# A change to a kernel

A Trainium2 kernel in raw Bass. Each change is traced through the code before it is run; then its result is given, and at the end why.

## The inputs

The reference program's inputs, by name, type and shape:

~~~text
x: float32 [1024, 768]
src: int32 [16384]
dst: int32 [16384]
L0_gnn_W1: float32 [768, 6144]
L0_gnn_a_src1: float32 [8, 768]
L0_gnn_a_dst1: float32 [8, 768]
L0_gnn_b1: float32 [6144]
L0_gnn_W2: float32 [6144, 768]
L0_gnn_a_src2: float32 [1, 768]
L0_gnn_a_dst2: float32 [1, 768]
L0_gnn_b2: float32 [768]
L1_gnn_W: float32 [768, 768]
L1_gnn_b: float32 [768]
~~~

## The kernel

This version passes the check below. Parts that the changes do not touch are left out, as marked.

~~~python
from contextlib import ExitStack
import concourse.bass as bass
from concourse import mybir
P = 128
F32 = mybir.dt.float32
F32R = mybir.dt.float32r
F16 = mybir.dt.float16
BF16 = mybir.dt.bfloat16
I32 = mybir.dt.int32
U16 = mybir.dt.uint16
ALU = mybir.AluOpType
ACT = mybir.ActivationFunctionType
# ... lines 13 to 18 left out
START = 16
# ... lines 20 to 26 left out
def startup(nc, env):
# ... lines 28 to 30 left out
    H = a_s1.shape[0]
    NT, KT = N // P, D // P
    HALF = N // 2
# ... lines 34 to 41 left out
    with ExitStack() as ctx:
        def sb(name, shape, dt):
            return ctx.enter_context(nc.sbuf_tensor(name, shape, dt))
        sem = Sems(nc, ctx)
# ... lines 46 to 123 left out
        def low_digit(dve, g, b):
            dve.wait_ge(s_high, g * NT + (b + 1 + START))
            dve.scalar_tensor_tensor(out=digits[:, b, 0:HALF], in0=digits[:, b, HALF:N], scalar=float(DIGIT),
                                     in1=packed[:, b, :], op0=ALU.mult, op1=ALU.add).then_inc(s_low, 1)
        def add_counts(dve, g, b):
            dve.wait_ge(s_low, g * NT + (b + 1 + START))
            dve.wait_ge(s_add, g * NT + (b + 1 - NT + START))
            dve.tensor_tensor(ct[:, b, :], ct[:, b, :], digits[:, b, :], ALU.add).then_inc(s_add, 1)
        def keep_mask(eng, t):
# ... lines 133 to 136 left out
            else:
                eng.tensor_scalar(mask[:, t, :], turned, -FAR, FAR, ALU.mult, ALU.add).then_inc(s_mk[1], 1)
        @block.sync
        def _(sp):
# ... lines 141 to 144 left out
            for s in (*s_a, *s_w):
                sp.sem_inc(s, START)
            with sp.Fori(0, NG) as g:
                for i in range(HG):
                    h = sp.snap(g * HG + i)
                    sp.wait_ge(s_v, g * (2 * KT * HG) + (2 * KT * (i - HG + 1) + START))
                    sp.sem_inc(s_turn, 1)
                    sp.dma_start(arow[:, i, 0, :], a_s1[bass.ds(h, 1), :].to_broadcast([P, D])).then_inc(s_a[i], 16)
                    sp.dma_start(arow[:, i, 1, :], a_d1[bass.ds(h, 1), :].to_broadcast([P, D])).then_inc(s_a[i], 16)
                    for k in range(KT):
                        sp.wait_ge(s_v, g * (2 * KT * HG) + (2 * KT * (i - 1) + 2 * (k + 1) + START))
                        sp.sem_inc(s_turn, 1)
# ... lines 157 to 167 left out
        def _(pool):
# ... lines 169 to 178 left out
            pool.sem_inc(s_xlo, START)
# ... lines 180 to 186 left out
        def _(dve):
# ... lines 188 to 197 left out
            dve.tensor_scalar(edge_f[:, 2, :], edge_i[:, 0, :], -float(DIGIT + 1), 1.0, ALU.mult,
                              ALU.add).then_inc(s_prep, 1)
            dve.wait_ge(s_iota, 3)
            dve.wait_ge(s_prep, 5)
            for s in (s_hot, s_v, s_vc, s_low, s_add, s_ln, s_bank):
                dve.sem_inc(s, START)
            dve.wait_ge(s_x, 16)
            def w_sum(g, i, q):
# ... lines 206 to 211 left out
                dve.tensor_tensor_reduce(junk[:, q % 2, :], wv[:, k, :], arow[:, i, sd, :], 1.0, 0.0,
                                         ALU.mult, ALU.add, vsum[:, q:q + 1]).then_inc(s_v, 1)
# ... lines 214 to 218 left out
            def ln_step(g, n):
# ... lines 220 to 229 left out
                elif n < 3 * HG:
# ... lines 231 to 233 left out
                    dve.sem_inc(s_lnturn, 1)
                    ins = dve.bn_aggr(mv[:, i, :], stats[:, i, :, :].rearrange("p a b -> p (a b)"))
                else:
# ... lines 237 to 241 left out
                    elif m == 1:
                        ins = dve.tensor_scalar(c[0], mv[:, :, 1:2].rearrange("p t o -> p (t o)"), EPS_LN, None,
                                                ALU.add)
# ... lines 245 to 249 left out
                    elif m == 4:
                        ins = dve.tensor_tensor(c[4], c[1], c[3], ALU.add)
# ... lines 252 to 256 left out
            with dve.Fori(0, NG) as g:
                c0 = dve.snap(g * CG)
# ... lines 259 to 304 left out
        def _(act):
            for s in (s_bfree, s_high, s_xhi, s_root, s_xn, s_xr):
                act.sem_inc(s, START)
            act.wait_ge(s_iota, 1)
            with act.Fori(0, NG) as g:
# ... lines 310 to 316 left out
                act.sem_inc(s_xturn, 1)
# ... lines 318 to 321 left out
                for i in range(HG):
                    tile = bass.ds(g * HG + i, 1)
                    act.wait_ge(s_xn, g * HG + (i + 1 + START))
                    act.sem_inc(s_xturn, 1)
                    act.activation(xt[:, tile, :], xt[:, tile, :], ACT.Relu, scale=root[:, 5, i:i + 1])\
                        .then_inc(s_xr, 1)
                for i in range(HG):
                    tile = bass.ds(g * HG + i, 1)
                    act.wait_ge(s_xr, g * HG + (i + 1 + START))
                    act.sem_inc(s_xturn, 1)
# ... lines 332 to 344 left out
        def _(pe):
            pe.sem_inc(s_used, START)
# ... lines 347 to 390 left out
                turned = psum[:, t % 6, :].bitcast(BF16)
                for s in range(NT):
                    if t == 0:
                        pe.wait_ge(s_near, s + 1)
                    mm = pe.transpose(turned[:, s * P:(s + 1) * P], near[:, s, t * P:(t + 1) * P], ident_b[:])
                mm.then_inc(s_mp, 1)
def rstd_steps(dve, mv, root, s_ln, done, s_root, roots=1, cols=slice(None)):
    r = [root[:, i, cols] for i in range(6)]
    dve.wait_ge(s_ln, done)
    dve.tensor_scalar(r[0], mv[:, cols, 1:2].rearrange("p t o -> p (t o)"), EPS_LN, None, ALU.add).then_inc(s_ln, 1)
    dve.wait_ge(s_root, roots)
    dve.reciprocal(r[2], r[1]).then_inc(s_ln, 1)
    dve.wait_ge(s_ln, done + 2)
    dve.tensor_tensor(r[3], r[0], r[2], ALU.mult).then_inc(s_ln, 1)
    dve.wait_ge(s_ln, done + 3)
    dve.scalar_tensor_tensor(out=r[4], in0=r[1], scalar=1.0, in1=r[3], op0=ALU.mult, op1=ALU.add).then_inc(s_ln, 1)
    dve.wait_ge(s_ln, done + 4)
    dve.tensor_scalar(r[3], r[4], 0.5, None, ALU.mult).then_inc(s_ln, 1)
    dve.wait_ge(s_ln, done + 5)
    dve.reciprocal(r[5], r[3]).then_inc(s_ln, 1)
    return done + 6
def heads(nc, env):
    W1, W2, b1c = env["W1"], env["W2"], env["b1c"]
    xh, xl, ct, lc, lc02 = (env[k] for k in ("xh", "xl", "ct", "lc", "lc02"))
    logit_rows, mask_dram, ab_dram, h2_dram = (env[k] for k in ("logit_rows", "mask_dram", "ab_dram", "h2_dram"))
    D = W2.shape[1]
    H = W1.shape[1] // D
    N = ct.shape[2]
    NT, KT = N // P, D // P
    HALF = N // 2
    DT = HALF // P
    S = START
    with ExitStack() as ctx:
        def sb(name, shape, dt):
            return ctx.enter_context(nc.sbuf_tensor(name, shape, dt))
        sem = Sems(nc, ctx)
        h2ps = ctx.enter_context(nc.psum_tensor("h2ps", [P, 6, 512], F32))
        bank = [ctx.enter_context(nc.psum_tensor(f"bank{i}", [P, 512], F32)) for i in range(2)]
        ph = [sb(f"p_high{i}", [P, NT, HALF], F16) for i in range(2)]
        pl = [sb(f"p_low{i}", [P, NT, HALF], F16) for i in range(2)]
        zh = sb("z_high", [P, KT, HALF], F32R)
        zl = sb("z_low", [P, KT, HALF], F32R)
        w1r = sb("w1_raw", [P, 2, KT, P], F32)
        w1h = sb("w1_high", [P, 2, KT, P], F32R)
        w1l = sb("w1_low", [P, 2, KT, P], F32R)
        w2r = sb("w2_raw", [P, 2, D], F32)
        w2h = sb("w2_high", [P, 2, D], F32R)
        w2l = sb("w2_low", [P, 2, D], F32R)
        hh = sb("h_high", [P, 3, HALF], F32R)
        hl = sb("h_low", [P, 3, HALF], F32R)
        work = sb("work", [P, 6, HALF], F32)
        zt, ut, et = (work[:, 2 * i:2 * i + 2, :] for i in range(3))
        ab_rows = [sb(f"ab_rows{i}", [P, 2, HALF], F32) for i in range(2)]
        as_row = sb("as_row", [P, N], F32)
        mask = sb("mask_half", [P, DT, N], BF16)
        ta = sb("ta", [P, 2, HALF], F32)
        tb = sb("tb", [P, 2, HALF], F32)
        psums = sb("p_sums", [P, 2, HALF], F32)
        rden = sb("rden", [P, HALF], F32)
        den = sb("den", [P, HALF], F32)
        junk = sb("junk_m", [P, 2, N], BF16)
        top = sb("top", [P, 4, DT], F32)
        ab = [sb(f"ab{i}", [P, 2, DT], F32) for i in range(2)]
        b1u = [sb(f"b1u{i}", [P, KT], F32) for i in range(2)]
        ones = sb("ones", [P, P], F32)
        m_ones = sem("ones_made")
        m_mask = sem("mask_half_loaded")
        m_as = sem("as_row_loaded")
        m_top = sem("maxima_taken")
        m_sp = sem("sp_waits_over")
        m_small = sem("maxima_steps")
        m_turn = sem("maximum_begun")
        m_ab = sem("ab_columns_made")
        m_abs = sem("ab_columns_stored")
        m_abr = [sem(f"ab_rows_loaded{i}") for i in range(2)]
        m_b1 = sem("b1_columns_taken")
        m_terms = sem("exponent_terms_made")
        m_expo = sem("exponents_made")
        m_exp = sem("exponentials_made")
        m_p = sem("weights_made")
# ... lines 471 to 476 stand in the diff
        m_z = sem("z_ready")
        m_zt = sem("z_scaled")
        m_zh = sem("z_high_done")
        m_zl = sem("z_low_done")
        m_w1 = [sem(f"w1_loaded{i}") for i in range(2)]
        m_w2 = [sem(f"w2_loaded{i}") for i in range(2)]
        m_w1h, m_w1l = sem("w1_high_done"), sem("w1_low_done")
        m_w2h, m_w2l = sem("w2_high_done"), sem("w2_low_done")
        m_h = sem("h_ready")
        m_u = sem("h_biased")
        m_neg = sem("h_negative_part")
        m_eexp = sem("h_exp")
        m_elu = sem("h_elu")
        m_hh = sem("h_high_done")
        m_hl = sem("h_low_done")
        m_o = sem("h2_added")
        m_keep = sem("h2_half_copied")
        m_zero = sem("h2_zeroed")
        m_store = sem("h2_half_stored")
        block = ctx.enter_context(nc.Block())
        W1v = W1.rearrange("(k p) (c j) -> p k c j", p=P, j=P)
        W2v = W2.rearrange("(c p) d -> p c d", p=P)
        def counter(eng, u0):
            cache = {}
            def at(j, per, n):
                if isinstance(u0, int):
                    return (u0 + j) * per + n + S
                if per not in cache:
                    cache[per] = eng.snap(u0 * per)
                return cache[per] + (j * per + n + S)
            return at
        def load_stats(sp, v):
            hv, fv = (sp.snap(n) if not isinstance(v, int) else n for n in (v % H, (v // H) % 2))
            sp.wait_ge(m_top, v * DT + S)
            sp.sem_inc(m_sp, 1)
            sp.dma_start(as_row[:], logit_rows[bass.ds(hv, 1), :].to_broadcast([P, N])).then_inc(m_as, 16)
            sp.dma_start(mask[:], mask_dram[bass.ds(fv, 1), :, :, :]).then_inc(m_mask, 16)
        def spread(sp, v, par):
            sp.wait_ge(m_ab, v + (1 + S))
            sp.sem_inc(m_sp, 1)
            sp.wait_ge(m_terms, v * NT + (S - NT))
            sp.sem_inc(m_sp, 1)
            sp.dma_start(ab_dram[par].rearrange("a (t p) -> p a t", p=P), ab[par][:],
                         allow_slow_non_contiguous=True).then_inc(m_abs, 16)
            sp.wait_ge(m_abs, v * 16 + (16 + S))
            sp.sem_inc(m_sp, 1)
            sp.dma_start(ab_rows[par][:], ab_dram[par].partition_broadcast(P)).then_inc(m_abr[par], 16)
        def maxima(dve, v, par):
            hv, tv = (dve.snap(n) if not isinstance(v, int) else n for n in (v % H, ((v // H) % 2) * DT))
            dve.wait_ge(m_as, v * 16 + (16 + S))
            dve.wait_ge(m_mask, v * 16 + (16 + S))
            dve.wait_ge(m_ab, v + S)
            for t in range(DT):
                dve.wait_ge(m_top, v * DT + (t - 1 + S))
                dve.sem_inc(m_turn, 1)
                dve.tensor_tensor_reduce(junk[:, t % 2, :], mask[:, t, :], as_row[:], 1.0, FAR, ALU.add,
                                         ALU.max, top[:, 0, t:t + 1]).then_inc(m_top, 1)
            ad = lc[:, bass.ds(tv, DT), bass.ds(hv + H, 1)].rearrange("p t o -> p (t o)")
            dve.wait_ge(m_top, v * DT + (DT + S))
            dve.tensor_tensor(top[:, 1, :], top[:, 0, :], ad, ALU.add).then_inc(m_small, 1)
            dve.wait_ge(m_small, v * 2 + (1 + S))
            dve.scalar_tensor_tensor(out=top[:, 2, :], in0=top[:, 1, :], scalar=SLOPE, in1=top[:, 1, :],
                                     op0=ALU.mult, op1=ALU.max).then_inc(m_small, 1)
            dve.wait_ge(m_small, v * 2 + (2 + S))
            dve.wait_ge(m_abs, v * 16 + S)
            dve.tensor_tensor(ab[par][:, 0, :], ad, top[:, 2, :], ALU.subtract)
            dve.scalar_tensor_tensor(out=ab[par][:, 1, :], in0=ad, scalar=SLOPE, in1=top[:, 2, :],
                                     op0=ALU.mult, op1=ALU.subtract).then_inc(m_ab, 1)
        def exponent_terms(dve, at, j, s, par, hv):
            if s == 0:
                dve.wait_ge(m_abr[par], at(j, 8, 8 if par else 16))
            dve.wait_ge(m_p, at(j, NT, s - 1))
            dve.tensor_scalar(ta[:, s % 2, :], ab_rows[par][:, 0, :], lc[:, s, bass.ds(hv, 1)], 0.0, ALU.add,
                              ALU.min)
            dve.wait_ge(m_pl, at(j, NT, s - 1))
            dve.wait_ge(m_sum, at(j, NT, s - 1))
            dve.tensor_scalar(tb[:, s % 2, :], ab_rows[par][:, 1, :], lc02[:, s, bass.ds(hv, 1)], 0.0, ALU.add,
                              ALU.min).then_inc(m_terms, 1)
        def exponent(dve, at, j, s):
            dve.wait_ge(m_terms, at(j, NT, s + 1))
            dve.tensor_tensor(ta[:, s % 2, :], ta[:, s % 2, :], tb[:, s % 2, :], ALU.max).then_inc(m_expo, 1)
        def weights(dve, at, j, s, tv):
            dve.wait_ge(m_exp, at(j, NT, s + 1))
            dve.tensor_tensor(tb[:, s % 2, :], ta[:, s % 2, :], ct[:, s, bass.ds(tv, HALF)],
                              ALU.mult).then_inc(m_p, 1)
        def weights_low(dve, at, j, s, par):
            dve.wait_ge(m_ph, at(j, NT, s + 1))
            dve.tensor_tensor(pl[par][:, s, :], tb[:, s % 2, :], ph[par][:, s, :], ALU.subtract).then_inc(m_pl, 1)
        def z_scaled(dve, at, j, k):
            dve.wait_ge(m_z, at(j, KT, k + 1))
            if k < 2:
                dve.wait_ge(m_zl, at(j, KT, 0))
                dve.wait_ge(m_rden, at(j, 1, 1))
            else:
                dve.wait_ge(m_zl, at(j, KT, k - 1))
            dve.tensor_tensor(zt[:, k % 2, :], bank[(k + 1) % 2][:], rden[:], ALU.mult).then_inc(m_zt, 1)
        def z_low(dve, at, j, k):
            dve.wait_ge(m_zh, at(j, KT, k + 1))
            dve.tensor_tensor(zl[:, k, :], zt[:, k % 2, :], f32(zh[:, k, :]), ALU.subtract).then_inc(m_zl, 1)
        def w1_low(dve, at, j, i):
            dve.wait_ge(m_w1h, at(j, KT, i + 1))
            dve.tensor_tensor(w1l[:, i % 2, :, :], w1r[:, i % 2, :, :], f32(w1h[:, i % 2, :, :]),
                              ALU.subtract).then_inc(m_w1l, 1)
        def w2_low(dve, at, j, i):
            dve.wait_ge(m_w2h, at(j, KT, i + 1))
            dve.tensor_tensor(w2l[:, i % 2, :], w2r[:, i % 2, :], f32(w2h[:, i % 2, :]),
                              ALU.subtract).then_inc(m_w2l, 1)
        def h_negative(dve, at, j, i):
            dve.wait_ge(m_u, at(j, KT, i + 1))
            dve.wait_ge(m_hl, at(j, KT, i - 1))
            dve.tensor_scalar(et[:, i % 2, :], ut[:, i % 2, :], 0.0, None, ALU.min).then_inc(m_neg, 1)
        def h_elu(dve, at, j, i):
            dve.wait_ge(m_eexp, at(j, KT, i + 1))
            dve.scalar_tensor_tensor(out=et[:, i % 2, :], in0=et[:, i % 2, :], scalar=-1.0, in1=ut[:, i % 2, :],
                                     op0=ALU.add, op1=ALU.max).then_inc(m_elu, 1)
        def h_low(dve, at, j, i):
            dve.wait_ge(m_hh, at(j, KT, i + 1))
            dve.tensor_tensor(hl[:, i % 3, :], et[:, i % 2, :], f32(hh[:, i % 3, :]), ALU.subtract).then_inc(m_hl, 1)
        def exponential(act, at, j, s):
            act.wait_ge(m_expo, at(j, NT, s + 1))
            act.activation(ta[:, s % 2, :], ta[:, s % 2, :], ACT.Exp).then_inc(m_exp, 1)
        def weights_high(act, at, j, s, par):
            act.wait_ge(m_p, at(j, NT, s + 1))
            if s == 0:
                act.wait_ge(m_z, at(j, KT, -KT))
            act.activation(ph[par][:, s, :], tb[:, s % 2, :], ACT.Copy).then_inc(m_ph, 1)
        def z_high(act, at, j, k):
            act.wait_ge(m_zt, at(j, KT, k + 1))
            if k == 0:
                act.wait_ge(m_h, at(j, KT, 0))
            act.activation(zh[:, k, :], zt[:, k % 2, :], ACT.Copy).then_inc(m_zh, 1)
        def w1_high(act, at, j, i):
            act.wait_ge(m_w1[i % 2], at(j, 8 * KT, 16 * (i // 2 + 1)))
            act.wait_ge(m_h, at(j, KT, i - 1))
            act.activation(w1h[:, i % 2, :, :], w1r[:, i % 2, :, :], ACT.Copy).then_inc(m_w1h, 1)
        def w2_high(act, at, j, i):
            act.wait_ge(m_w2[i % 2], at(j, 8 * KT, 16 * (i // 2 + 1)))
            act.wait_ge(m_o, at(j, KT, i - 1))
            act.activation(w2h[:, i % 2, :], w2r[:, i % 2, :], ACT.Copy).then_inc(m_w2h, 1)
        def h_biased(act, at, j, i):
            act.wait_ge(m_h, at(j, KT, i + 1))
            if i == 0:
                act.wait_ge(m_b1, at(j, 1, 1))
            act.wait_ge(m_elu, at(j, KT, i - 1))
            act.activation(ut[:, i % 2, :], bank[(i + 1) % 2][:], ACT.Identity, bias=b1u[j][:, i:i + 1]).then_inc(m_u, 1)
        def h_exp(act, at, j, i):
            act.wait_ge(m_neg, at(j, KT, i + 1))
            act.activation(et[:, i % 2, :], et[:, i % 2, :], ACT.Exp).then_inc(m_eexp, 1)
        def h_high(act, at, j, i):
# ... lines 626 to 634 stand in the diff
            for s in (m_as, m_mask, m_abs, *m_abr, *m_w1, *m_w2, m_store):
                sp.sem_inc(s, S)
            for i in range(2):
                sp.dma_start(w1r[:, i, :, :], W1v[:, :, i, :]).then_inc(m_w1[i], 16)
# ... lines 639 to 644 stand in the diff
                    at = counter(sp, u0)
                    for j in range(2):
                        u = sp.snap(u0 + j)
                        head = sp.snap(u % H)
                        tile0 = sp.snap(head * KT)
                        next0 = sp.snap(((u + 1) % H) * KT)
                        behind = [sp.snap(tile0 + (i + 2) if i < KT - 2 else next0 + (i + 2 - KT))
# ... lines 652 to 658 stand in the diff
                                sp.sem_inc(m_sp, 1)
                                sp.dma_start(w1r[:, W1_AT[t] % 2, :, :], W1v[:, :, tile(W1_AT[t]), :])\
                                    .then_inc(m_w1[W1_AT[t] % 2], 16)
                            if t in W2_AT:
                                sp.wait_ge(m_w2l, at(j, KT, W2_AT[t] + 1))
# ... lines 664 to 679 stand in the diff
                sp.wait_ge(m_w2[i], 16 * (KT * H + 1) + S)
        @block.gpsimd
        def _(pool):
# ... lines 683 to 694 stand in the diff
            at = counter(pool, 0)
            for s in range(NT):
                add(at, 0, s, 0)
            with pool.Fori(0, 2 * H, 2) as u0:
                at = counter(pool, u0)
                for j in range(2):
                    for s in range(NT):
                        add(at, j + 1, s, (j + 1) % 2)
        @block.vector
        def _(dve):
            for s in (m_top, m_small, m_ab, m_terms, m_expo, m_p, m_pl, m_deneps, m_rden, m_zt, m_zl, m_w1l,
                      m_w2l, m_neg, m_elu, m_hl, m_keep, m_zero, m_b1):
                dve.sem_inc(s, S)
            for b in range(6):
# ... lines 709 to 719 stand in the diff
                    at = counter(dve, u0)
                    for j in range(2):
                        v = dve.snap(u0 + (j + 1))
                        hv = dve.snap(v % H)
                        tv = dve.snap(((v // H) % 2) * HALF)
# ... lines 725 to 730 stand in the diff
                                dve.tensor_scalar(den[:], bank[0][:], EPS_DEN, XS, ALU.add, ALU.mult)\
                                    .then_inc(m_deneps, 1)
                                dve.wait_ge(m_deneps, at(j, 1, 1))
                                dve.wait_ge(m_zt, at(j, KT, 0))
                                dve.reciprocal(rden[:], den[:]).then_inc(m_rden, 1)
# ... lines 736 to 756 stand in the diff
                                w1_low(dve, at, j, W1_AT[t])
                            if s is not None:
# ... lines 759 to 766 stand in the diff
                for b in range(3, 6):
                    dve.tensor_copy(work[:, b, :], h2ps[:, b, :]).then_inc(m_keep, 1)
                dve.wait_ge(m_keep, hn * 6 + (6 + S))
                for b in range(6):
                    dve.memset(h2ps[:, b, :], 0.0).then_inc(m_zero, 1)
        @block.scalar
        def _(act):
# ... lines 774 to 782 stand in the diff
                    at = counter(act, u0)
                    for j in range(2):
                        par = (j + 1) % 2
                        for t in STEPS:
                            k, i, s = t - 1, t - 7, P_AT.get(t)
                            if 0 <= i < KT:
                                h_biased(act, at, j, i)
                            if t in W1_AT:
                                w1_high(act, at, j, W1_AT[t])
                            if 0 <= k < KT:
                                z_high(act, at, j, k)
                            if 0 <= i < KT:
                                h_exp(act, at, j, i)
                            if t in W2_AT:
                                w2_high(act, at, j, W2_AT[t])
                            if 0 <= i < KT:
# ... lines 799 to 804 stand in the diff
                for b in range(3):
                    act.activation(work[:, b, :], h2ps[:, b, :], ACT.Copy).then_inc(m_keep, 1)
        @block.tensor
        def _(pe):
            for s in (m_den, m_z, m_h, m_o):
                pe.sem_inc(s, S)
            pe.wait_ge(m_ones, 1)
            def product(out, terms, **kw):
                for n, (a, b) in enumerate(terms):
                    mm = pe.matmul(out, a, b, start=(n == 0), stop=(n == len(terms) - 1), **kw)
                return mm
            def z_tile(at, j, k):
                if k == 0:
                    pass
                elif k == 1:
                    pe.wait_ge(m_deneps, at(j, 1, 1))
                else:
                    pe.wait_ge(m_zt, at(j, KT, k - 1))
                for s in range(NT):
                    if k == 0:
                        pe.wait_ge(m_pl, at(j, NT, s + 1))
                    kk = slice(k * P, (k + 1) * P)
                    for n, (a, b) in enumerate(((xh, ph), (xh, pl), (xl, ph))):
                        mm = pe.matmul(bank[(k + 1) % 2][:], a[:, s, kk], b[j][:, s, :], start=(s == 0 and n == 0),
                                       stop=(s == NT - 1 and n == 2))
                mm.then_inc(m_z, 1)
            def h_tile(at, j, i):
                pe.wait_ge(m_w1l, at(j, KT, i + 1))
                if i < 2:
                    pe.wait_ge(m_zt, at(j, KT, KT - 1 + i))
                else:
                    pe.wait_ge(m_u, at(j, KT, i - 1))
                for k in range(KT):
                    if i == 0:
                        pe.wait_ge(m_zl, at(j, KT, k + 1))
                    for n, (a, b) in enumerate(((w1h, zh), (w1h, zl), (w1l, zh))):
                        mm = pe.matmul(bank[(i + 1) % 2][:], a[:, i % 2, k, :], b[:, k, :], start=(k == 0 and n == 0),
                                       stop=(k == KT - 1 and n == 2))
                mm.then_inc(m_h, 1)
            def h2_tile(at, j, i, hn):
                pe.wait_ge(m_hl, at(j, KT, i + 1))
                pe.wait_ge(m_w2l, at(j, KT, i + 1))
                if j == 0 and i == 0:
                    pe.wait_ge(m_zero, hn * 6 + (6 + S))
                for a, b in ((hh, w2h), (hh, w2l), (hl, w2h)):
                    for t in range(DT):
                        at0 = t * D
                        while at0 < (t + 1) * D:
                            to = min((t + 1) * D, (at0 // 512 + 1) * 512)
                            mm = pe.matmul(h2ps[:, at0 // 512, at0 % 512:at0 % 512 + to - at0],
                                           a[:, i % 3, t * P:(t + 1) * P], b[:, i % 2, at0 - t * D:to - t * D],
                                           start=False, stop=True, skip_group_check=True)
                            at0 = to
                mm.then_inc(m_o, 1)
            with pe.Fori(0, 2 * H, H) as half:
                hn = pe.snap(half // H)
                with pe.Fori(0, H, 2) as pair:
                    u0 = pe.snap(half + pair)
                    at = counter(pe, u0)
                    for j in range(2):
                        pe.wait_ge(m_sum, at(j, NT, NT))
                        pe.matmul(bank[0][:], ones[:], psums[:, j, :], start=True, stop=True).then_inc(m_den, 1)
                        for k in range(KT):
                            z_tile(at, j, k)
                        h_tile(at, j, 0)
                        h_tile(at, j, 1)
                        for i in range(2, KT):
                            h_tile(at, j, i)
                            h2_tile(at, j, i - 2, hn)
                        h2_tile(at, j, KT - 2, hn)
                        h2_tile(at, j, KT - 1, hn)
def second_logits(nc, env):
    h2_dram, mask_dram, row_dram, row2_dram = (env[k] for k in ("h2_dram", "mask_dram", "row_dram", "row2_dram"))
    a_s2, a_d2 = env["a_s2"], env["a_d2"]
    ct, hh, hl, lc2, ab2, dinv = (env[k] for k in ("ct", "h2h", "h2l", "lc2", "ab2", "dinv"))
    NT, N = ct.shape[1], ct.shape[2]
    D = a_s2.shape[1]
    HT = NT // 2
    with ExitStack() as ctx:
        def sb(name, shape, dt):
            return ctx.enter_context(nc.sbuf_tensor(name, shape, dt))
        sem = Sems(nc, ctx)
# ... lines 887 to 945 left out
        def _(dve):
            dve.wait_ge(t_a, 32)
            for t in range(NT):
                if t % HT == 0:
                    dve.wait_ge(t_h[t // HT], 16)
                for sd in range(2):
# ... lines 952 to 954 left out
                    dve.tensor_tensor_reduce(junk[:, sd, 0:D], hraw[:, t, :], arow[:, sd, :], 1.0, 0.0, ALU.mult,
                                             ALU.add, lc2[:, sd, t:t + 1]).then_inc(t_sum, 1)
# ... lines 957 to 967 left out
            dve.tensor_scalar(deg[:, 0, :], ps[:, 3, 0:2 * NT].rearrange("p (t o) -> p t o", o=2)[:, :, 0:1]
                              .rearrange("p t o -> p (t o)"), 1.0, None, ALU.add).then_inc(t_dg, 1)
# ... lines 970 to 974 left out
            dve.tensor_tensor(deg[:, 4, :], deg[:, 3, :], deg[:, 1, :], ALU.add).then_inc(t_dg, 1)
# ... lines 976 to 983 left out
            for t in range(NT):
# ... lines 985 to 990 left out
                dve.tensor_tensor_reduce(junk[:, t % 2, :], mask[:, t // HT, t % HT, :], as_row[:], 1.0, FAR,
                                         ALU.add, ALU.max, small[:, 0, t:t + 1]).then_inc(t_max, 1)
            dve.wait_ge(t_max, NT)
            dve.tensor_tensor(small[:, 1, :], small[:, 0, :], lc2[:, 1, :], ALU.add).then_inc(t_small, 1)
# ... lines 995 to 1032 left out
def second_attention(nc, env):
    x, b2, row2_dram = env["x"], env["b2"], env["row2_dram"]
    ct, hh, hl, lc2, dinv, xt, mv = (env[k] for k in ("ct", "h2h", "h2l", "lc2", "dinv", "xt", "mv"))
    NT, N = ct.shape[1], ct.shape[2]
    D = x.shape[1]
    HT, HALF = NT // 2, N // 2
    with ExitStack() as ctx:
        def sb(name, shape, dt):
            return ctx.enter_context(nc.sbuf_tensor(name, shape, dt))
        sem = Sems(nc, ctx)
# ... lines 1043 to 1048 left out
        tb = sb("tb2", [P, 2, HALF], F32)
# ... lines 1050 to 1075 left out
        def _(pool):
            pool.wait_ge(t_x, 16)
            pool.wait_ge(t_b2, 16)
            for t in range(NT):
                pool.tensor_tensor(xt[:, t, :], xt[:, t, :], b2row[:], ALU.add).then_inc(t_xb, 1)
# ... lines 1081 to 1083 left out
        def _(dve):
            dve.wait_ge(t_ab, 16)
            def terms(n):
# ... lines 1087 to 1089 left out
                dve.tensor_scalar(ta[:, n % 2, :], ab_rows[:, 0, halves(hf)], lc2[:, 0, s:s + 1], 0.0, ALU.add,
                                  ALU.min)
                dve.tensor_scalar(tb[:, n % 2, :], ab_rows[:, 1, halves(hf)], lc2[:, 2, s:s + 1], 0.0, ALU.add,
                                  ALU.min).then_inc(t_terms, 1)
                dve.wait_ge(t_terms, n + 1)
                dve.tensor_tensor(ta[:, n % 2, :], ta[:, n % 2, :], tb[:, n % 2, :], ALU.max).then_inc(t_expo, 1)
            def rest(n):
                hf, s = divmod(n, NT)
                dve.wait_ge(t_exp, n + 1)
                dve.tensor_tensor(tb[:, n % 2, :], ta[:, n % 2, :], ct[:, s, halves(hf)], ALU.mult).then_inc(t_p, 1)
                dve.wait_ge(t_ph, n + 1)
                dve.tensor_tensor(pl[hf][:, s, :], tb[:, n % 2, :], f32(ph[hf][:, s, :]), ALU.subtract)\
                    .then_inc(t_pl, 1)
            def tile_out(t):
                a, b = ps[:, 2 * (t % 4), :], ps[:, 2 * (t % 4) + 1, :]
                dve.wait_ge(t_o, t + 1)
                dve.tensor_scalar(rd[:, 0, t:t + 1], b[:, D - 384:D - 383], EPS_DEN, None, ALU.add).then_inc(t_rd, 1)
# ... lines 1107 to 1110 left out
                for c, bankc in enumerate((a, b)):
                    part = xt[:, t, c * 384:(c + 1) * 384]
                    dve.scalar_tensor_tensor(out=part, in0=bankc[:, 0:384], scalar=rd[:, 1, t:t + 1], in1=part,
                                             op0=ALU.mult, op1=ALU.add).then_inc(t_x1, 1)
# ... lines 1115 to 1130 left out
        def _(act):
            for n in range(2 * NT):
# ... lines 1133 to 1136 left out
                act.activation(ph[hf][:, s, :], tb[:, n % 2, :], ACT.Copy).then_inc(t_ph, 1)
# ... lines 1138 to 1154 left out
def convolution(nc, env):
    Wg, bg, out = env["Wg"], env["bg"], env["out"]
    ct, dinv, xt, mv = (env[k] for k in ("ct", "dinv", "xt", "mv"))
    NT, N = ct.shape[1], ct.shape[2]
    D = Wg.shape[1]
    KT = D // P
    HALF = N // 2
    HT = NT // 2
    with ExitStack() as ctx:
        def sb(name, shape, dt):
            return ctx.enter_context(nc.sbuf_tensor(name, shape, dt))
        sem = Sems(nc, ctx)
# ... lines 1167 to 1214 left out
        def _(pool):
# ... lines 1216 to 1220 left out
            for t in range(NT):
                pool.wait_ge(g_xs, 2 * t + 1)
                pool.tensor_tensor(xt[:, t, :], xt[:, t, :], bgrow[:], ALU.add).then_inc(g_xb, 1)
        @block.vector
        def _(dve):
            dve.wait_ge(g_c, 2)
            def tile_in(s):
# ... lines 1228 to 1233 left out
                dve.tensor_tensor(diag, diag, ident[:], ALU.add).then_inc(g_ci, 1)
# ... lines 1235 to 1257 left out
            for t in range(NT):
                dve.wait_ge(g_o, t + 1)
                dve.wait_ge(g_xb, t + 1)
                for c in range(2):
                    part = xt[:, t, c * 384:(c + 1) * 384]
                    dve.scalar_tensor_tensor(out=part, in0=ps[:, 2 + 2 * (t % 3) + c, 0:384],
                                             scalar=dinv[:, 2, t:t + 1], in1=part, op0=ALU.mult,
                                             op1=ALU.add).then_inc(g_y, 1)
# ... lines 1266 to 1310 left out
def build(nc, x, src, dst, W1, a_s1, a_d1, b1, W2, a_s2, a_d2, b2, Wg, bg, out):
    N, D = x.shape
    H = a_s1.shape[0]
    NT, KT, HALF = N // P, D // P, N // 2
# ... lines 1315 to 1355 left out
~~~

## The check

Each version is built for the chip and then run in the instruction-level simulator with its race detector on. The run must end, and the outputs must be finite and agree with the reference within bounds. A version can fail by a data race, a semaphore race, a deadlock, NaN or inf, wrong values, a read of memory that it has not written, or a refusal by the build. The simulator fills memory that was never written with NaN and refuses most reads of bytes that still belong to an earlier tile. The race detector takes semaphore waits and drains, with what follows from them, as order. Queue order serves between TensorE's matmuls and transposes, except in the row-tile case below; on another engine it does not order a compute instruction's write after an earlier compute instruction's read, whatever the distance. It also counts as data races, when nothing orders them, two engines on one PSUM bank and 32-partition quadrant, reads included; two matmuls from different row tiles of one tiling mode into one bank and quadrant; and two Pool instructions in which different Q7 cores both read or both write the same 16 partitions, the cores being counted from each operand's start partition. A wait on an engine's compute instruction covers its earlier compute instructions. Most reads of SBUF or PSUM bytes last written under another tensor's name are refused, padding included.

## Change 1, to the kernel above

~~~diff
--- before.py
+++ after.py
@@ -471,6 +471,7 @@
         m_ph = sem("weights_high")
         m_pl = sem("weights_low")
         m_sum = sem("weights_summed")
+        m_sumturn = sem("weights_sum_begun")
         m_den = sem("denominator_ready")
         m_deneps = sem("denominator_kept")
         m_rden = sem("denominator_inverted")
@@ -626,9 +627,10 @@
             act.wait_ge(m_elu, at(j, KT, i + 1))
             act.wait_ge(m_o, at(j, KT, i - 2))
             act.activation(hh[:, i % 3, :], et[:, i % 2, :], ACT.Copy).then_inc(m_hh, 1)
-        W1_AT = {1: 0, 2: 1, 7: 2, 8: 3, 9: 4, 10: 5}
-        W2_AT = {1: 0, 2: 1, 9: 2, 10: 3, 11: 4, 12: 5}
-        P_AT = {3: 0, 4: 1, 5: 2, 8: 3, 9: 4, 10: 5, 11: 6, 12: 7}
+        W1_AT = {0: 0, 1: 1, 7: 2, 8: 3, 9: 4, 10: 5}
+        W2_AT = {0: 0, 1: 1, 9: 2, 10: 3, 11: 4, 12: 5}
+        P_AT = {2: 0, 3: 1, 4: 2, 5: 3, 8: 4, 9: 5, 10: 6, 11: 7}
+        MAXIMA_AT = 13
         STEPS = range(14)
         @block.sync
         def _(sp):
@@ -639,6 +641,7 @@
                 sp.dma_start(w2r[:, i, :], W2v[:, i, :]).then_inc(m_w2[i], 16)
             load_stats(sp, 0)
             spread(sp, 0, 0)
+            load_stats(sp, 1)
             with sp.Fori(0, 2 * H, H) as half:
                 with sp.Fori(0, H, 2) as pair:
                     u0 = sp.snap(half + pair)
@@ -652,7 +655,8 @@
                                   for i in range(KT)]
                         def tile(i):
                             return bass.ds(behind[i], 1)
-                        load_stats(sp, u + 1)
+                        spread(sp, u + 1, (j + 1) % 2)
+                        load_stats(sp, u + 2)
                         for t in STEPS:
                             if t in W1_AT:
                                 sp.wait_ge(m_w1l, at(j, KT, W1_AT[t] + 1))
@@ -664,16 +668,14 @@
                                 sp.sem_inc(m_sp, 1)
                                 sp.dma_start(w2r[:, W2_AT[t] % 2, :], W2v[:, tile(W2_AT[t]), :])\
                                     .then_inc(m_w2[W2_AT[t] % 2], 16)
-                            if t == 1:
-                                spread(sp, u + 1, (j + 1) % 2)
                 hn = sp.snap(half // H)
                 sp.wait_ge(m_keep, hn * 6 + (6 + S))
                 sp.sem_inc(m_sp, 1)
                 sp.dma_start(h2_dram[bass.ds(hn, 1), :, :, :], work[:]).then_inc(m_store, 16)
             sp.wait_ge(m_store, 32 + S)
             sp.wait_ge(m_abs, 16 * (2 * H + 1) + S)
-            sp.wait_ge(m_as, 16 * (2 * H + 1) + S)
-            sp.wait_ge(m_mask, 16 * (2 * H + 1) + S)
+            sp.wait_ge(m_as, 16 * (2 * H + 2) + S)
+            sp.wait_ge(m_mask, 16 * (2 * H + 2) + S)
             sp.wait_ge(m_abr[0], 16 * (H + 1) + S)
             for i in range(2):
                 sp.wait_ge(m_w1[i], 16 * (KT * H + 1) + S)
@@ -683,12 +685,12 @@
             pool.memset(ones[:], 1.0).then_inc(m_ones, 1)
             pool.sem_inc(m_sum, S)
             def add(at, j, s, par):
+                pool.wait_ge(m_p, at(j, NT, s + 1))
                 if s == 0:
-                    return
-                pool.wait_ge(m_p, at(j, NT, s + 1))
-                if s == 1:
+                    pool.sem_inc(m_sumturn, 1)
                     pool.wait_ge(m_den, at(j, 1, -1))
-                    pool.tensor_tensor(psums[:, par, :], tb[:, 0, :], tb[:, 1, :], ALU.add).then_inc(m_sum, 2)
+                    pool.sem_inc(m_sumturn, 1)
+                    pool.tensor_copy(psums[:, par, :], tb[:, 0, :]).then_inc(m_sum, 1)
                 else:
                     pool.wait_ge(m_sum, at(j, NT, s))
                     pool.tensor_tensor(psums[:, par, :], psums[:, par, :], tb[:, s % 2, :], ALU.add).then_inc(m_sum, 1)
@@ -709,11 +711,14 @@
                 dve.memset(h2ps[:, b, :], 0.0).then_inc(m_zero, 1)
             maxima(dve, 0, 0)
             at = counter(dve, 0)
-            for s in range(NT):
-                exponent_terms(dve, at, 0, s, 0, 0)
-                exponent(dve, at, 0, s)
-                weights(dve, at, 0, s, 0)
-                weights_low(dve, at, 0, s, 0)
+            for s in range(NT + 1):
+                if s < NT:
+                    exponent_terms(dve, at, 0, s, 0, 0)
+                    exponent(dve, at, 0, s)
+                if s >= 1:
+                    weights(dve, at, 0, s - 1, 0)
+                    weights_low(dve, at, 0, s - 1, 0)
+            maxima(dve, 1, 1)
             with dve.Fori(0, 2 * H, H) as half:
                 with dve.Fori(0, H, 2) as pair:
                     u0 = dve.snap(half + pair)
@@ -725,6 +730,7 @@
                         par = (j + 1) % 2
                         for t in STEPS:
                             k, i, s = t - 1, t - 7, P_AT.get(t)
+                            low = P_AT.get(t - 1)
                             if t == 0:
                                 dve.wait_ge(m_den, at(j, 1, 1))
                                 dve.wait_ge(m_rden, at(j, 1, 0))
@@ -736,21 +742,22 @@
                                 dve.wait_ge(m_u, at(j, KT, -KT))
                                 dve.tensor_copy(b1u[j][:], b1c[:, bass.ds(dve.snap(((u0 + j) % H) * KT), KT)])\
                                     .then_inc(m_b1, 1)
-                                maxima(dve, v, par)
                             if 0 <= k < KT:
                                 if k == 0:
                                     dve.wait_ge(m_store, (half // H) * 16 + S)
                                 z_scaled(dve, at, j, k)
                             if 0 <= i < KT:
                                 h_negative(dve, at, j, i)
+                            if low is not None:
+                                weights_low(dve, at, j + 1, low, par)
                             if s is not None:
                                 exponent_terms(dve, at, j + 1, s, par, hv)
-                            if 0 <= k < KT:
-                                z_low(dve, at, j, k)
                             if 0 <= i < KT:
                                 h_elu(dve, at, j, i)
                             if s is not None:
                                 exponent(dve, at, j + 1, s)
+                            if 0 <= k < KT:
+                                z_low(dve, at, j, k)
                             if 0 <= i < KT:
                                 h_low(dve, at, j, i)
                             if t in W1_AT:
@@ -759,8 +766,8 @@
                                 weights(dve, at, j + 1, s, tv)
                             if t in W2_AT:
                                 w2_low(dve, at, j, W2_AT[t])
-                            if s is not None:
-                                weights_low(dve, at, j + 1, s, par)
+                            if t == MAXIMA_AT:
+                                maxima(dve, dve.snap(u0 + (j + 2)), j)
                 hn = dve.snap(half // H)
                 dve.wait_ge(m_o, half * KT + (H * KT + S))
                 dve.wait_ge(m_hl, half * KT + (H * KT + S))
@@ -774,9 +781,11 @@
             for s in (m_exp, m_ph, m_zh, m_w1h, m_w2h, m_u, m_eexp, m_hh):
                 act.sem_inc(s, S)
             at = counter(act, 0)
-            for s in range(NT):
-                exponential(act, at, 0, s)
-                weights_high(act, at, 0, s, 0)
+            for s in range(NT + 1):
+                if s < NT:
+                    exponential(act, at, 0, s)
+                if s >= 1:
+                    weights_high(act, at, 0, s - 1, 0)
             with act.Fori(0, 2 * H, H) as half:
                 with act.Fori(0, H, 2) as pair:
                     u0 = act.snap(half + pair)
@@ -799,6 +808,7 @@
                                 h_high(act, at, j, i)
                             if s is not None:
                                 exponential(act, at, j + 1, s)
+                            if s is not None:
                                 weights_high(act, at, j + 1, s, par)
                 act.wait_ge(m_o, half * KT + (H * KT + S))
                 act.wait_ge(m_hl, half * KT + (H * KT + S))
~~~

### Trace

1. Hunks in order.
 - `m_sumturn` is a new semaphore.
 - `W1_AT`/`W2_AT` put tiles 0 and 1 at steps 0 and 1. `P_AT` becomes {2:0, 3:1, 4:2, 5:3, 8:4, 9:5, 10:6, 11:7}. `MAXIMA_AT = 13`.
 - SP: `load_stats(sp, 1)` moves to the prologue. The loop does `spread(u + 1)` then `load_stats(u + 2)`, and the end counts become 2H+2.
 - Pool: `add` at s=0 now copies `tb[:, 0, :]` into `psums`, with m_sum +1.
 - DVE: the prologue is skewed and `maxima(dve, 1, 1)` added. In the loop `weights_low` moves one step later, `z_low` goes after `exponent`, and maxima(u+2) runs at step 13.
 - ACT: the prologue is skewed the same way, and the loop is unchanged in effect.

2. Stats loads. Does load v overwrite `as_row`/`mask` while maxima(v-1) reads? `sp.wait_ge(m_top, v * DT + S)` needs all DT=4 reductions of each v below. Load 1 waits 4+S, after maxima(0). At u=0 load 2 waits 8+S, supplied by the prologue maxima(1). At u=2H-1 load 2H+1 waits for maxima(2H), run at step 13 of u=2H-2. Loads 0..2H+1 are 2H+2, matching the end waits. maxima(v) waits 16v+16+S, and load v+1 starts only after it, so no foreign increment can meet that wait.

3. Spread. At u=0 `spread(1)` waits m_ab 2+S (prologue maxima) and m_terms 8-8+S. At a middle u it waits m_terms u*8+S, hence all terms through u-1. Those are the last readers of `ab_rows[par]`, whose loads also ended the reads of `ab_dram[par]`. Stores 0..2H give 2H+1, which is the end wait. Par 0 row loads are 0,2,..,2H = H+1, matching. `exponent_terms` for v=1 wants 1*8+8=16 on m_abr[1], and for v=2 2*8+16=32.

4. Column buffer. maxima(u+2) is called with par j. Does it overwrite `ab[j]` during the store of u? `dve.wait_ge(m_abs, v * 16 + S)` needs stores 0..u+1, and SP issues store u+1 at the start of trip u without needing anything from step 13. The last maxima(2H+1) needs store 2H, issued in trip 2H-1. No cycle here. `top` reuse is held by `dve.wait_ge(m_ab, v + S)`.

5. Pool sums. Increments were 2+6=8 and are now 1+7=8. s=1 waits m_sum 1, the copy. `psums[:, par, :]` for v: `m_den, at(j, 1, -1)` with j+1 needs v-1 den matmuls, through v-2, the last reader of that half. Both operands of the copy are fp32 SBUF, legal for Pool. PE waits m_sum 8.

6. `tb` and `ta` slots. terms(s) writes `ta` after m_p s-1, so weights(s-2) has read it. It writes `tb` after m_pl s-1 and m_sum s-1. At s=2 that is m_sum 1, the new copy of tb[0]. At s=0 it is -1 relative: low part and sum of s=6 of the previous head, slot 0. ACT's read for `ph` finishes before weights_low via m_ph.
 Is weights_low in time? Steps 3,4,5,6,9..12 carry low 0..7, and each precedes `exponent_terms` in the same step where there is one.

7. Prologue by hand. DVE: terms0, exponent0; terms1, exponent1, weights0, low0; terms2 waits m_p 1, m_pl 1, m_sum 1. ACT: exp0; exp1, high0. exp1 waits m_expo 2, issued before weights0, so no cycle. Trip 8 does weights7 and low7 on DVE, high7 on ACT. All eight are produced.

8. Loop cycle check. At step 5 DVE order is z_scaled(4), low(2), terms(3), exponent(3), z_low(4), weights(3). ACT order is z_high(4), exponential(3), weights_high(3). z_high needs only m_zt, and `exponent` needs no ACT work of this step, so both drain. At step 9: h_negative(2), low? P_AT(8)=4 gives low(4), terms(5), h_elu(2), exponent(5), h_low(2), w1_low(4), weights(5), w2_low(2). ACT: h_biased(2), w1_high(4), h_exp(2), w2_high(2), then h_high(2), exponential(5). Each wait between these two queues is met by an earlier entry of the other queue.

9. Weight tiles at step 0. w1_high(0) waits m_h -1 relative: previous h_tile 4, the last user of slot 0. w2_high(0) waits m_o -1 relative: previous h2_tile 4. Step 1 waits for tiles 5. The low copies follow m_w1h/m_w2h. SP reloads slots after m_w1l/m_w2l, with 3 loads per slot per head = 48 = 8*KT.

10. PSUM suspicion. weights(7) moved from step 12 to 11, so m_sum 8 may come before h_biased(5) reads `bank[0]` (i=5, (5+1)%2=0). Can the next den matmul write bank 0 then? PE issues it after `h2_tile(at, j, KT - 1, hn)`, which waits `m_hl` 6. h_low(5) follows m_hh, m_elu, m_eexp, m_neg and m_u 6, which is that very read. Ordered. z_tile(0) in bank 1 follows likewise for h_biased(4).

11. `ph`/`pl`. weights_high(0) at step 2 waits m_z `at(j+1, KT, -KT)`, every z tile of u-1, the last user of ph[par]; pl is written after m_ph 1, which carries this. z_tile(0) waits m_pl s+1 per tile.

12. `work`. z_low later: z_scaled(k) waits m_zl k-1, so zt[k%2] has been read by z_low(k-2). At a half's end ACT waits m_hl full; h_low(5) at step 12 is after z_low(5) at step 6. The following write of `work[0]` waits m_store at k=0.

13. Build side. One more semaphore and a few more snaps of `u0 + (j + 2)`; the Trainium skill gives the 256 on the core, of which some are reserved, and the total and the register room are in lines not printed. No buffer grows.

14. Weighing: no fault was found. The riskiest new access is the earlier den matmul into bank 0 against ACT's last read, closed by `pe.wait_ge(m_hl, at(j, KT, i + 1))` in h2_tile. Next is Pool's copy of tb[0], closed by `dve.wait_ge(m_sum, at(j, NT, s - 1))`. The forecast is that the version passes.

Verdict before the run: it passes the check (chance of passing: 86 in 100).

### Result

The version passed the check.

## Why change 1 passed

A near version deadlocked:

~~~text
DeadlockException: Deadlock detected!
simulate(): machine quiescent with 26 timeline(s) still parked — deadlock:
  core 0 I-2314: parked on SemWait { wait: SyncWait { sync_type: semaphore, id: 151, ant_name: Some("ab_columns_made"), wait_mode: sem_ge_reg, wait_value: None, wait_reg: Some("SP_tmp_2311") }, receive_overhead_ns: 0 }
  core 0 I-2652: parked on SemWait { wait: SyncWait { sync_type: semaphore, id: 159, ant_name: Some("weights_made"), wait_mode: sem_ge_imm, wait_value: Some(18), wait_reg: None }, receive_overhead_ns: 8 }
[cut]
~~~

From that version to this one:

~~~diff
--- before.py
+++ after.py
@@ -472,4 +472,5 @@
         m_pl = sem("weights_low")
         m_sum = sem("weights_summed")
+        m_sumturn = sem("weights_sum_begun")
         m_den = sem("denominator_ready")
         m_deneps = sem("denominator_kept")
@@ -685,10 +686,10 @@
             pool.sem_inc(m_sum, S)
             def add(at, j, s, par):
+                pool.wait_ge(m_p, at(j, NT, s + 1))
                 if s == 0:
-                    return
-                pool.wait_ge(m_p, at(j, NT, s + 1))
-                if s == 1:
+                    pool.sem_inc(m_sumturn, 1)
                     pool.wait_ge(m_den, at(j, 1, -1))
-                    pool.tensor_tensor(psums[:, par, :], tb[:, 0, :], tb[:, 1, :], ALU.add).then_inc(m_sum, 2)
+                    pool.sem_inc(m_sumturn, 1)
+                    pool.tensor_copy(psums[:, par, :], tb[:, 0, :]).then_inc(m_sum, 1)
                 else:
                     pool.wait_ge(m_sum, at(j, NT, s))
~~~

The place that could most easily have hung is the skewed prologue, where DVE issues `exponent_terms` for s=2 before `weights` for s=1. Those terms wait `m_sum, at(j, NT, s - 1)`, 17 with S=16. The version reaches 17 because Pool's s=0 step needs only m_p 17, given by weights(0), and m_den 15, met by PE's opening `sem_inc` of 16, and then runs `pool.tensor_copy(psums[:, par, :], tb[:, 0, :]).then_inc(m_sum, 1)`.

In the near version s=0 returns, and the first m_sum increment comes from s=1, which waits for m_p 16+2=18. That needs weights(1), queued behind terms(2): a cycle. The message shows a wait on "weights_made" for 18; it names no engine, but this is likely Pool's. The "ab_columns_made" wait, with an SP register, is likely `spread(sp, u + 1, ...)` at u=0, starved because `maxima(dve, 1, 1)` stands after the stuck loop.

The kernel before the change kept the paired add safely: its prologue ran weights(1) before terms(2). Inside its head loop weights(1) at step 4 also precedes terms(2) at step 5; in the near version and in this one they stand at steps 3 and 4, in the same order. The deciding rule comes from the code: an in-order queue cannot pass a wait whose increment depends on its own later instruction.

On a chip. No chip run of this version is shown, and a pass in the simulator leaves that open.

The trace in hindsight. The forecast was right. Step 6 decides it with "At s=2 that is m_sum 1, the new copy", together with step 7's prologue order. Neither step writes down what the copy itself waits for: m_p 1 relative, given by weights(0). Step 7 closes only the ACT cycle, so the Pool cycle is left half closed.

Step 4 is false if read beyond the same trip: "without needing anything from step 13". For u of 1 or more, spread(u+1) waits m_ab u+2+S, which maxima(u+1) supplies at step 13 of trip u-1. There is still no cycle.

The other counts recompute correctly. Step 13 rested on left-out lines for semaphores and registers; the passing build settles that doubt, and the run settles the cycle checks of steps 4, 7 and 8.

To carry over. When a prologue is skewed so that a later stage's first wait moves ahead of an earlier stage, trace each semaphore it waits on through the helper engine, and check that the helper's first increment needs only work already queued ahead; a helper that consumes two items before its first increment may not fit the skew.
